# A change to a kernel

A Trainium2 kernel in raw Bass for eight cores. Each change is traced through the code before it is run; then its result is given, and at the end why.

## The inputs

From the reference program:

~~~python
kernel_name = 'mk_dlrm_tower_d1_rec_r8_3e640b'
~~~

The reference program's inputs, by name, type and shape, before any split over the cores:

~~~text
dense_ctx: float32 [2048, 16]
ids: int32 [2048, 32]
tbl_0: float32 [1250, 64]
tbl_1: float32 [1250, 64]
tbl_2: float32 [1000, 64]
tbl_3: float32 [12500, 64]
tbl_4: float32 [125000, 64]
tbl_5: float32 [1250, 64]
tbl_6: float32 [1000, 64]
tbl_7: float32 [1250, 64]
tbl_8: float32 [1250, 64]
tbl_9: float32 [125000, 64]
tbl_10: float32 [1000, 64]
tbl_11: float32 [12500, 64]
tbl_12: float32 [1000, 64]
tbl_13: float32 [1000, 64]
tbl_14: float32 [125000, 64]
tbl_15: float32 [1000, 64]
tbl_16: float32 [1000, 64]
tbl_17: float32 [12500, 64]
tbl_18: float32 [1250, 64]
tbl_19: float32 [1000, 64]
tbl_20: float32 [12500, 64]
tbl_21: float32 [1000, 64]
tbl_22: float32 [1250, 64]
tbl_23: float32 [1000, 64]
tbl_24: float32 [1000, 64]
tbl_25: float32 [1000, 64]
tbl_26: float32 [1250, 64]
tbl_27: float32 [1250, 64]
tbl_28: float32 [12500, 64]
tbl_29: float32 [12500, 64]
tbl_30: float32 [1000, 64]
tbl_31: float32 [1000, 64]
W_top1: float32 [512, 512]
b_top1: float32 [512]
W_top2: float32 [512, 256]
b_top2: float32 [256]
W_top3: float32 [256, 1]
L0_rec_kernel: float32 [64, 496, 64]
~~~

## The kernel

This version passes the check below.

~~~python
from contextlib import ExitStack
import numpy as np
import concourse.bass as bass
from concourse import mybir
F32 = mybir.dt.float32
I32 = mybir.dt.int32
U32 = mybir.dt.uint32
ALU = mybir.AluOpType
ACT = mybir.ActivationFunctionType
CORES = 8
BATCH, FIELDS, DIM, DENSE = 2048, 32, 64, 16
H1, H2 = 512, 256
N = BATCH // CORES
SUBS = N // 128
PAIRS = FIELDS * (FIELDS - 1) // 2
PHASES = FIELDS // 2
Z_BLOCKS = (PAIRS + DENSE) // 128
H1_BLOCKS, H2_BLOCKS = H1 // 128, H2 // 128
T_SLOTS = 3
PROD_SLOTS = 8
Z_BANK_PHASES = (1, 3, 5)
LOOKUP_FIELDS = {0: (2, 6), 2: (10, 12), 4: (13, 15), 6: (16, 19)}
LOOKUP_PHASES = list(LOOKUP_FIELDS)
LOOKUP_CHUNKS = 8
ORDER = [f for f in range(FIELDS) if all(f not in pair for pair in LOOKUP_FIELDS.values())]
for phase, pair in LOOKUP_FIELDS.items():
    ORDER[2 * phase:2 * phase] = pair
def pair_row(r, c):
    r, c = sorted((ORDER[r], ORDER[c]))
    return r * (FIELDS - 1) - r * (r - 1) // 2 + c - r - 1
def units_in_order():
    units = []
    for m in range(1, PHASES):
        left = list(range(m))
        if len(units) % 2:
            units.append((m, left.pop(min(1, m - 1))))
        if len(left) % 2:
            left = left[1:] + left[:1] if left[0] == 0 else left
        units += [(m, k) for k in left]
    return units
UNITS = units_in_order()
TAILS = PHASES // 2
K_COLS = len(UNITS) * 2 * DIM
def unit_col(m, k):
    return (m * (m - 1) // 2 + k) * 2 * DIM
def tail_col(t):
    return K_COLS + t * DIM
def plan():
    items = [(b[0], (a, b), None) for a, b in zip(UNITS[::2], UNITS[1::2])]
    half = max(i for i, item in enumerate(items) if item[0] <= PHASES // 2 - 1) + 1
    items.insert(half, (PHASES // 2 - 1, None, 0))
    items.append((PHASES - 1, None, 1))
    z_rows = [None] * (Z_BLOCKS * 128)
    for i, (_, units, group) in enumerate(items):
        bank, place = divmod(i // 2, 16)
        for q in range(4):
            row = 128 * (2 * bank + i % 2) + 32 * q + 2 * place
            if units is None:
                t = 4 * group + q
                z_rows[row] = pair_row(4 * t, 4 * t + 1)
                z_rows[row + 1] = pair_row(4 * t + 2, 4 * t + 3)
            else:
                m, k = units[q % 2]
                c = 2 * m + q // 2
                z_rows[row] = pair_row(2 * k, c)
                z_rows[row + 1] = pair_row(2 * k + 1, c)
    for j in range(2):
        for q in range(4):
            for e in range(2):
                z_rows[128 * (2 + j) + 32 * q + 30 + e] = PAIRS + 8 * j + 2 * q + e
    assert sorted(z_rows) == list(range(PAIRS + DENSE))
    return items, z_rows
HALVES = (slice(0, 64), slice(64, 128))
ITEM_LIST, Z_ROWS = plan()
ITEMS = len(ITEM_LIST)
FIRST_ITEM = [min(i for i, x in enumerate(ITEM_LIST) if x[0] >= m) for m in range(PHASES)]
POOL_ITEMS = [50, 54, 58]
def one_hots_before(item):
    chunks = [(n, j) for n in (2, 3) for j in range(LOOKUP_CHUNKS)]
    return chunks[4:][2 * item - 2:2 * item] if item else chunks[:4]
def transposed_before(p):
    return max(0, FIRST_ITEM[p] - (0 if p < 5 else 1 if p < 8 else 2))
def transpose_before(item):
    return [p for p in range(1, PHASES) if transposed_before(p) == item]
def gather_after(p, field):
    last = transposed_before(p) - 8
    return last if field else (last + transposed_before(p - 1) - 8) // 2
def by_vector(i):
    return i + 1 - sum(j <= i for j in POOL_ITEMS)
def wait_multiplied(engine, i, vector_sem, pool_sem):
    if i in POOL_ITEMS:
        engine.wait_ge(pool_sem, POOL_ITEMS.index(i) + 1)
    else:
        engine.wait_ge(vector_sem, by_vector(i))
def dlrm_tower(nc, ids, lookup_ids, lookup_rows, tables, lookup_tables, k_phases, k_tails, w1, b1, w2, b2, w3, dense,
               sel_in, ident_in, y_out):
    ctx = ExitStack()
    with ctx:
        def sb(name, shape, dt=F32):
            return ctx.enter_context(nc.sbuf_tensor(name, shape, dt))
        def psum(name, shape):
            return ctx.enter_context(nc.psum_tensor(name, shape, F32))
        def sem(name):
            return ctx.enter_context(nc.semaphore(name))
        k_sb = sb("k_sb", [128, K_COLS + TAILS * DIM])
        idx = sb("idx", [128, PHASES * 2 * SUBS], I32)
        wanted = sb("wanted", [128, len(LOOKUP_PHASES), 2, N], I32)
        row_of = sb("row_of", [128, LOOKUP_CHUNKS])
        stage = sb("stage", [128, PHASES, SUBS, 2, DIM])
        looked_in = sb("looked_in", [128, len(LOOKUP_PHASES), 2, LOOKUP_CHUNKS, DIM])
        e_t = sb("e_t", [128, PHASES, N])
        e_tail = sb("e_tail", [128, TAILS, N])
        prod = sb("prod", [128, PROD_SLOTS // 2, 4, 2, N])
        one_hot = [prod[:, 2 * n:2 * n + 2].rearrange("p a q j n -> p (a q j) n").rearrange(
            "p (c f) n -> p c f n", f=2) for n in range(2)]
        one_hot += [k_sb[:, unit_col(m, 0):unit_col(m, 0) + LOOKUP_CHUNKS * 2 * N].rearrange(
            "p (c f n) -> p c f n", c=LOOKUP_CHUNKS, f=2) for m in (13, 10)]
        t_sb = sb("t_sb", [128, 4, N])
        w1_sb = sb("w1_sb", [128, Z_BLOCKS, H1])
        w2_sb = sb("w2_sb", [128, H1_BLOCKS, H2])
        w3_sb = sb("w3_sb", [128, H2_BLOCKS])
        b1_sb = sb("b1_sb", [128, H1_BLOCKS])
        b2_sb = sb("b2_sb", [128, H2_BLOCKS])
        z_sb = sb("z_sb", [128, Z_BLOCKS, N])
        dense_sb = sb("dense_sb", [128, 2, N])
        h1_sb = sb("h1_sb", [128, H1_BLOCKS, N])
        h2_sb = sb("h2_sb", [128, H2_BLOCKS, N])
        y_sb = sb("y_sb", [1, N])
        sel = sb("sel", [128, 62])
        ident = sb("ident", [128, 128])
        t_ps = psum("t_ps", [128, T_SLOTS, 4, N])
        z_ps = psum("z_ps", [128, 2, N])
        e_ps = psum("e_ps", [128, 2, N])
        ident_loaded = sem("ident_loaded")
        sel_loaded = sem("sel_loaded")
        idx_loaded = sem("idx_loaded")
        rows_loaded = sem("rows_loaded")
        wanted_loaded = [sem(f"wanted_loaded{p}") for p in LOOKUP_PHASES]
        lookups_loaded = [sem(f"lookups_loaded{p}") for p in LOOKUP_PHASES]
        one_hot_ready = sem("one_hot_ready")
        k_loaded = [sem(f"k_loaded{m}") for m in range(PHASES)]
        dense_zeroed = sem("dense_zeroed")
        dense_loaded = sem("dense_loaded")
        mlp_weights_loaded = sem("mlp_weights_loaded")
        gathered = [sem(f"gathered{p}") for p in range(PHASES)]
        transposed = sem("transposed")
        e_t_ready = sem("e_t_ready")
        e_tail_ready = sem("e_tail_ready")
        items_formed = sem("items_formed")
        items_multiplied = sem("items_multiplied")
        items_copied = sem("items_copied")
        pool_multiplied = sem("pool_multiplied")
        items_summed = sem("items_summed")
        z_stored = sem("z_stored")
        h1_formed = sem("h1_formed")
        h1_stored = sem("h1_stored")
        h2_formed = sem("h2_formed")
        h2_stored = sem("h2_stored")
        y_formed = sem("y_formed")
        y_stored = sem("y_stored")
        y_written = sem("y_written")
        def e_out(p):
            return (z_ps if p in Z_BANK_PHASES else e_ps)[:, 0, :]
        def h1_out(n):
            return t_ps[:, 2, n, :]
        def prod_slot(i):
            return prod[:, i // 2 % (PROD_SLOTS // 2), :, i % 2, :]
        def by_pairs(chunks):
            return chunks.rearrange("p (a b) n -> p a b n", b=2)
        def rows_of(i):
            _, units, group = ITEM_LIST[i]
            if units is None:
                return by_pairs(e_tail[:, 4 * group:4 * group + 4, :])
            first, second = units[0][1], units[1][1]
            return e_t[:, first:second + 1:second - first, :].unsqueeze(1).to_broadcast([128, 2, 2, N])
        block = ctx.enter_context(nc.Block())
        @block.gpsimd
        def _(pool):
            nc.gpsimd.memset(dense_sb[:], 0.0).then_inc(dense_zeroed, 1)
            pool.wait_ge(idx_loaded, 16)
            for p in range(PHASES):
                if p in LOOKUP_PHASES:
                    continue
                for field in range(2):
                    if p >= 8:
                        pool.wait_ge(items_formed, gather_after(p, field))
                    elif p >= 5:
                        pool.wait_ge(e_t_ready, p - 3 + field)
                    for sub in range(SUBS):
                        column = (p * 2 + field) * SUBS + sub
                        pool.indirect_dma_start(
                            stage[:, p, sub, field, :], None, tables[2 * p + field],
                            bass.IndirectOffsetOnAxis(
                                ap=idx[:, column:column + 1].bitcast(U32), axis=0),
                        ).then_inc(gathered[p], 16)
            for n, i in enumerate(POOL_ITEMS):
                pool.wait_ge(items_summed, i // 2 * 2 - PROD_SLOTS + 2)
                pool.wait_ge(items_copied, n + 1)
                nc.gpsimd.tensor_tensor(
                    by_pairs(prod_slot(i)), by_pairs(t_sb[:]), rows_of(i), ALU.mult
                ).then_inc(pool_multiplied, 1)
        @block.sync
        def _(sp):
            def load_k(m):
                sp.dma_start(k_sb[:, unit_col(m, 0):unit_col(m, m)], k_phases[m]
                             ).then_inc(k_loaded[m], 16)
            def load_lookup(n):
                sp.dma_start(wanted[:, n], lookup_ids[:, n]).then_inc(wanted_loaded[n], 16)
                sp.dma_start(looked_in[:, n], lookup_tables[n]).then_inc(lookups_loaded[n], 16)
            sp.dma_start(idx[:], ids).then_inc(idx_loaded, 16)
            sp.dma_start(row_of[:], lookup_rows).then_inc(rows_loaded, 16)
            load_lookup(0)
            sp.wait_ge(lookups_loaded[0], 16)
            sp.dma_start(ident[:], ident_in).then_inc(ident_loaded, 16)
            load_lookup(1)
            load_k(1)
            sp.wait_ge(lookups_loaded[1], 16)
            load_k(2)
            load_k(3)
            load_lookup(2)
            load_k(4)
            sp.dma_start(sel[:], sel_in).then_inc(sel_loaded, 16)
            sp.wait_ge(lookups_loaded[2], 16)
            load_lookup(3)
            for m in range(5, 7):
                load_k(m)
            sp.wait_ge(dense_zeroed, 1)
            for q in range(4):
                sp.dma_start(dense_sb[32 * q + 30:32 * q + 32], dense[q]).then_inc(dense_loaded, 16)
            for m in range(7, PHASES):
                sp.wait_ge(e_t_ready, m - 3)
                load_k(m)
                if m == 7:
                    sp.dma_start(k_sb[:, K_COLS:], k_tails).then_inc(k_loaded[0], 16)
            for to, source in ((w1_sb, w1), (w2_sb, w2), (w3_sb, w3), (b1_sb, b1), (b2_sb, b2)):
                sp.dma_start(to[:], source).then_inc(mlp_weights_loaded, 16)
        @block.tensor
        def _(pe):
            def transpose_phase(p):
                before = p - 2 if p in Z_BANK_PHASES else p - 1 if p - 1 not in Z_BANK_PHASES else p - 2
                if before >= 0:
                    pe.wait_ge(e_tail_ready, before + 1)
                if p in LOOKUP_PHASES:
                    look_up(p)
                    return
                pe.wait_ge(gathered[p], 2 * SUBS * 16)
                for sub in range(SUBS):
                    last = nc.tensor.transpose(e_out(p)[:, sub * 128:(sub + 1) * 128],
                                               stage[:, p, sub].rearrange("p f d -> p (f d)"), ident[:])
                last.then_inc(transposed, 1)
            def look_up(p):
                n = LOOKUP_PHASES.index(p)
                pe.wait_ge(lookups_loaded[n], 16)
                for j in range(LOOKUP_CHUNKS):
                    pe.wait_ge(one_hot_ready, n * LOOKUP_CHUNKS + j + 1)
                    for field, here in enumerate(HALVES):
                        last = nc.tensor.matmul(e_out(p)[here], looked_in[:, n, field, j],
                                                one_hot[n][:, j, field],
                                                start=j == 0, stop=j == LOOKUP_CHUNKS - 1)
                last.then_inc(transposed, 1)
            def form(i):
                phase, units, group = ITEM_LIST[i]
                slot = i % T_SLOTS
                pe.wait_ge(e_t_ready, phase + 1)
                if i >= T_SLOTS:
                    wait_multiplied(pe, i - T_SLOTS, items_multiplied, items_copied)
                if units is None:
                    pe.wait_ge(k_loaded[0], 16)
                    for q in range(4):
                        t = 4 * group + q
                        col = tail_col(t)
                        for odd, here in enumerate(HALVES):
                            rows, m = HALVES[1 - odd], 2 * t + odd
                            last = nc.tensor.matmul(t_ps[here, slot, q, :], k_sb[rows, col:col + DIM],
                                                    e_t[rows, m, :], start=q % 2 == 0, stop=q % 2 == 1)
                else:
                    for m in sorted({m for m, _ in units}):
                        pe.wait_ge(k_loaded[m], 16)
                    for b, (m, k) in enumerate(units):
                        col = unit_col(m, k)
                        for a, rows in enumerate(HALVES):
                            last = nc.tensor.matmul(t_ps[:, slot, 2 * a + b, :],
                                                    k_sb[rows, col:col + 2 * DIM], e_t[rows, m, :],
                                                    start=b == 0, stop=b == 1)
                last.then_inc(items_formed, 1)
            def sum_two(i):
                if i == 0:
                    pe.wait_ge(sel_loaded, 16)
                    pe.wait_ge(e_tail_ready, Z_BANK_PHASES[-1] + 1)
                if i == 32:
                    pe.wait_ge(z_stored, 2)
                bank, place = divmod(i // 2, 16)
                selector = sel[:, 30 - 2 * place:62 - 2 * place]
                two = prod[:, i // 2 % (PROD_SLOTS // 2)]
                for j in range(2):
                    wait_multiplied(pe, i + j, items_multiplied, pool_multiplied)
                for q in range(4):
                    last = nc.tensor.matmul(z_ps[32 * q:32 * q + 32], selector, two[:, q],
                                            start=place == 0, stop=place == 15 or i == ITEMS - 2)
                last.then_inc(items_summed, 2)
            def h1_step(n, b, starts):
                return nc.tensor.matmul(h1_out(n), w1_sb[:, b, n * 128:(n + 1) * 128], z_sb[:, b, :],
                                        start=starts and b == 0 and n % 2 == 0,
                                        stop=b == Z_BLOCKS - 1 and n % 2 == 1)
            def h1_first_half(banks):
                for n in banks:
                    for b in range(Z_BLOCKS // 2):
                        h1_step(n, b, True)
            def mlp_end():
                for b in range(Z_BLOCKS // 2, Z_BLOCKS):
                    pe.wait_ge(z_stored, b + 1)
                    for n in range(H1_BLOCKS):
                        last = h1_step(n, b, False)
                        if b == Z_BLOCKS - 1 and n % 2:
                            last.then_inc(h1_formed, 2)
                for b in range(H1_BLOCKS):
                    pe.wait_ge(h1_stored, b + 1)
                    for j in range(H2_BLOCKS):
                        last = nc.tensor.matmul(t_ps[:, 0, 2 * j, :], w2_sb[:, b, j * 128:(j + 1) * 128],
                                                h1_sb[:, b, :], start=b == 0, stop=b == H1_BLOCKS - 1)
                        if b == H1_BLOCKS - 1:
                            last.then_inc(h2_formed, 1)
                for j in range(H2_BLOCKS):
                    pe.wait_ge(h2_stored, j + 1)
                    last = nc.tensor.matmul(t_ps[0:1, 1, 0, :], w3_sb[:, j:j + 1], h2_sb[:, j, :],
                                            start=j == 0, stop=j == H2_BLOCKS - 1)
                last.then_inc(y_formed, 1)
            look_up(0)
            pe.wait_ge(ident_loaded, 16)
            for i in range(ITEMS):
                for p in transpose_before(i):
                    transpose_phase(p)
                form(i)
                if i % 4 == 3 and i > 3:
                    sum_two(i - 7)
                    sum_two(i - 5)
            sum_two(ITEMS - 6)
            sum_two(ITEMS - 4)
            pe.wait_ge(mlp_weights_loaded, 5 * 16)
            pe.wait_ge(items_multiplied, by_vector(ITEMS - 3))
            h1_first_half((0, 1))
            sum_two(ITEMS - 2)
            h1_first_half((2, 3))
            mlp_end()
        @block.vector
        def _(dve):
            def multiply(i):
                if i >= PROD_SLOTS:
                    dve.wait_ge(items_summed, i // 2 * 2 - PROD_SLOTS + 2)
                if ITEM_LIST[i][1] is None:
                    dve.wait_ge(e_tail_ready, ITEM_LIST[i][0] + 1)
                else:
                    dve.wait_ge(e_t_ready, ITEM_LIST[i][0] + 1)
                dve.wait_ge(items_formed, i + 1)
                nc.vector.tensor_tensor(
                    by_pairs(prod_slot(i)), by_pairs(t_ps[:, i % T_SLOTS]), rows_of(i), ALU.mult
                ).then_inc(items_multiplied, 1)
            def one_hot_chunk(n, j):
                for field in range(2):
                    last = nc.vector.tensor_scalar(one_hot[n][:, j, field], wanted[:, n, field],
                                                   row_of[:, j:j + 1], None, ALU.is_equal)
                last.then_inc(one_hot_ready, 1)
            dve.wait_ge(rows_loaded, 16)
            for n in range(2):
                dve.wait_ge(wanted_loaded[n], 16)
                for j in range(LOOKUP_CHUNKS):
                    one_hot_chunk(n, j)
            for i in range(ITEMS):
                for n, j in one_hots_before(i):
                    if j == 0:
                        dve.wait_ge(wanted_loaded[n], 16)
                    one_hot_chunk(n, j)
                if i not in POOL_ITEMS:
                    multiply(i)
            dve.wait_ge(dense_loaded, 4 * 16)
            dve.wait_ge(items_summed, ITEMS)
            for j in range(2):
                nc.vector.tensor_tensor(z_sb[:, 2 + j, :], z_ps[:, j, :], dense_sb[:, j, :], ALU.add
                                        ).then_inc(z_stored, 1)
        @block.scalar
        def _(act):
            def copy_phase(p):
                act.wait_ge(transposed, p + 1)
                nc.scalar.copy(e_t[:, p, :], e_out(p)).then_inc(e_t_ready, 1)
                here = HALVES[p % 2]
                nc.scalar.copy(e_tail[here, p // 2, :], e_out(p)[here]).then_inc(e_tail_ready, 1)
            def copy_item(i):
                n = POOL_ITEMS.index(i)
                act.wait_ge(items_formed, i + 1)
                if n > 0:
                    act.wait_ge(pool_multiplied, n)
                nc.scalar.copy(t_sb[:], t_ps[:, i % T_SLOTS]).then_inc(items_copied, 1)
            def store_first_bank():
                act.wait_ge(items_summed, 32)
                for j in range(2):
                    nc.scalar.copy(z_sb[:, j, :], z_ps[:, j]).then_inc(z_stored, 1)
            def relu(to, source, bias):
                return nc.scalar.activation(to, source, ACT.Relu, bias=bias)
            act.wait_ge(rows_loaded, 16)
            nc.scalar.copy(y_sb[:, 0:1], row_of[0:1, 0:1])
            copy_phase(0)
            for i in range(ITEMS):
                for p in transpose_before(i):
                    copy_phase(p)
                if i in POOL_ITEMS:
                    copy_item(i)
                if i == 36:
                    store_first_bank()
            for n in range(H1_BLOCKS):
                act.wait_ge(h1_formed, n + 1)
                relu(h1_sb[:, n, :], h1_out(n), b1_sb[:, n:n + 1]
                     ).then_inc(h1_stored, 1)
            for j in range(H2_BLOCKS):
                act.wait_ge(h2_formed, j + 1)
                relu(h2_sb[:, j, :], t_ps[:, 0, 2 * j, :], b2_sb[:, j:j + 1]).then_inc(h2_stored, 1)
            act.wait_ge(y_formed, 1)
            nc.scalar.copy(y_sb[:], t_ps[0:1, 1, 0, :]).then_inc(y_stored, 1)
            act.wait_ge(y_stored, 1)
            act.dma_start(y_out, y_sb[:]).then_inc(y_written, 16)
            act.wait_ge(y_written, 16)
def kernel(**inputs):
    from concourse.bass_utils import run_bass_kernel_spmd
    nc = bass.Bass("TRN2", target_bir_lowering=False)
    repeated, per_core = {}, {}
    def declare(name, shape, dtype):
        return nc.dram_tensor(name, shape, mybir.dt.from_np(dtype), kind="ExternalInput").ap()
    def give(name, array):
        repeated[name] = np.ascontiguousarray(array)
        return declare(name, array.shape, array.dtype)
    def give_split(name, array):
        per_core[name] = np.ascontiguousarray(array)
        return declare(name, array.shape[1:], array.dtype)
    ordered = np.asarray(inputs["ids"])[:, ORDER]
    ids = ordered.reshape(CORES, SUBS, 128, FIELDS)
    ids = give_split("ids_in", ids.transpose(0, 2, 3, 1).reshape(CORES, 128, FIELDS * SUBS))
    wanted = ordered[:, [2 * p + field for p in LOOKUP_PHASES for field in range(2)]]
    wanted = wanted.reshape(CORES, 1, N, len(LOOKUP_PHASES), 2).transpose(0, 1, 3, 4, 2)
    wanted = give_split("lookup_ids_in", np.repeat(wanted, 128, axis=1))
    rows = np.arange(128 * LOOKUP_CHUNKS, dtype=np.float32).reshape(128, LOOKUP_CHUNKS)
    rows = give("lookup_rows_in", rows)
    dense = np.asarray(inputs["dense_ctx"]).reshape(CORES, N, 2, 4, 2)
    dense = give_split("dense_in", dense.transpose(0, 3, 4, 2, 1))
    looked_up = [f for pair in LOOKUP_FIELDS.values() for f in pair]
    tables = [None if f in looked_up else give(f"table_{f}", np.asarray(inputs[f"tbl_{f}"])) for f in ORDER]
    lookup_tables = []
    for p, pair in LOOKUP_FIELDS.items():
        both = np.zeros((128, 2, LOOKUP_CHUNKS, DIM), np.float32)
        for field, f in enumerate(pair):
            table = np.asarray(inputs[f"tbl_{f}"]).reshape(-1, LOOKUP_CHUNKS, DIM)
            both[:len(table), field] = table
        lookup_tables.append(give(f"lookup_table_{p}", both))
    k = np.asarray(inputs["L0_rec_kernel"])
    def weights(r, c):
        pair = k[:, pair_row(r, c), :]
        return pair if ORDER[r] < ORDER[c] else pair.T
    k_phases = [None]
    for m in range(1, PHASES):
        halves = [np.concatenate([weights(r, c) for r in range(2 * m)], axis=1) for c in (2 * m, 2 * m + 1)]
        k_phases.append(give(f"k{m}_in", np.concatenate(halves)))
    k_tails = give("k_tails_in", np.concatenate(
        [np.concatenate([weights(4 * t + 3, 4 * t + 2) for t in range(TAILS)], axis=1),
         np.concatenate([weights(4 * t, 4 * t + 1) for t in range(TAILS)], axis=1)]))
    w1 = give("w1_in", np.asarray(inputs["W_top1"])[Z_ROWS].reshape(Z_BLOCKS, 128, H1).transpose(1, 0, 2))
    b1 = give("b1_in", np.asarray(inputs["b_top1"]).reshape(H1_BLOCKS, 128).T)
    w2 = give("w2_in", np.asarray(inputs["W_top2"]).reshape(H1_BLOCKS, 128, H2).transpose(1, 0, 2))
    b2 = give("b2_in", np.asarray(inputs["b_top2"]).reshape(H2_BLOCKS, 128).T)
    w3 = give("w3_in", np.asarray(inputs["W_top3"]).reshape(H2_BLOCKS, 128).T)
    sel = np.zeros((128, 62), np.float32)
    sel[0:64, 30] = 1.0
    sel[64:128, 31] = 1.0
    sel = give("sel_in", sel)
    ident = give("ident_in", np.eye(128, dtype=np.float32))
    y = nc.dram_tensor("y_out", (1, N), F32, kind="ExternalOutput").ap()
    dlrm_tower(nc, ids, wanted, rows, tables, lookup_tables, k_phases, k_tails, w1, b1, w2, b2, w3, dense, sel, ident, y)
    in_maps = [{**repeated, **{name: a[core] for name, a in per_core.items()}} for core in range(CORES)]
    result = run_bass_kernel_spmd(nc, in_maps, core_ids=list(range(CORES)))
    return np.concatenate([result.results[core]["y_out"].reshape(N, 1) for core in range(CORES)])
~~~

## The check

Each version is built for the chip and then run in the instruction-level simulator with its race detector on. The run must end, and the outputs must be finite and agree with the reference within bounds. A version can fail by a data race, a semaphore race, a deadlock, NaN or inf, wrong values, a read of memory that it has not written, or a refusal by the build. The simulator fills memory that was never written with NaN and refuses most reads of bytes that still belong to an earlier tile.

## Change 1, to the kernel above

~~~diff
--- before.py
+++ after.py
@@ -3,6 +3,7 @@
 import concourse.bass as bass
 from concourse import mybir
 F32 = mybir.dt.float32
+F32R = mybir.dt.float32r
 I32 = mybir.dt.int32
 U32 = mybir.dt.uint32
 ALU = mybir.AluOpType
@@ -21,7 +22,9 @@
 Z_BANK_PHASES = (1, 3, 5)
 LOOKUP_FIELDS = {0: (2, 6), 2: (10, 12), 4: (13, 15), 6: (16, 19)}
 LOOKUP_PHASES = list(LOOKUP_FIELDS)
-LOOKUP_CHUNKS = 8
+ROWS = 8
+LOOKED_UP_BEFORE = {0: 0, 2: 0, 4: 2, 6: 5}
+ROUND_AFTER = {1: 1, 3: 2, 5: 3}
 ORDER = [f for f in range(FIELDS) if all(f not in pair for pair in LOOKUP_FIELDS.values())]
 for phase, pair in LOOKUP_FIELDS.items():
     ORDER[2 * phase:2 * phase] = pair
@@ -75,9 +78,6 @@
 ITEMS = len(ITEM_LIST)
 FIRST_ITEM = [min(i for i, x in enumerate(ITEM_LIST) if x[0] >= m) for m in range(PHASES)]
 POOL_ITEMS = [50, 54, 58]
-def one_hots_before(item):
-    chunks = [(n, j) for n in (2, 3) for j in range(LOOKUP_CHUNKS)]
-    return chunks[4:][2 * item - 2:2 * item] if item else chunks[:4]
 def transposed_before(p):
     return max(0, FIRST_ITEM[p] - (0 if p < 5 else 1 if p < 8 else 2))
 def transpose_before(item):
@@ -85,6 +85,9 @@
 def gather_after(p, field):
     last = transposed_before(p) - 8
     return last if field else (last + transposed_before(p - 1) - 8) // 2
+LOOKUP_END = LOOKUP_PHASES[-1] + 1
+JOBS = [job for i in range(ITEMS)
+        for job in [(p, field) for p in LOOKUP_PHASES if LOOKED_UP_BEFORE[p] == i for field in range(2)] + [i]]
 def by_vector(i):
     return i + 1 - sum(j <= i for j in POOL_ITEMS)
 def wait_multiplied(engine, i, vector_sem, pool_sem):
@@ -92,7 +95,7 @@
         engine.wait_ge(pool_sem, POOL_ITEMS.index(i) + 1)
     else:
         engine.wait_ge(vector_sem, by_vector(i))
-def dlrm_tower(nc, ids, lookup_ids, lookup_rows, tables, lookup_tables, k_phases, k_tails, w1, b1, w2, b2, w3, dense,
+def dlrm_tower(nc, ids, lookup_ids, spread_in, counts_in, tables, lookup_tables, k_phases, k_tails, w1, b1, w2, b2, w3, dense,
                sel_in, ident_in, y_out):
     ctx = ExitStack()
     with ctx:
@@ -102,20 +105,27 @@
             return ctx.enter_context(nc.psum_tensor(name, shape, F32))
         def sem(name):
             return ctx.enter_context(nc.semaphore(name))
+        def over(shapes):
+            with ExitStack() as row:
+                return [row.enter_context(nc.sbuf_tensor(name, shape, F32R)) for name, shape in shapes]
         k_sb = sb("k_sb", [128, K_COLS + TAILS * DIM])
         idx = sb("idx", [128, PHASES * 2 * SUBS], I32)
-        wanted = sb("wanted", [128, len(LOOKUP_PHASES), 2, N], I32)
-        row_of = sb("row_of", [128, LOOKUP_CHUNKS])
+        wanted = sb("wanted", [len(LOOKUP_PHASES), 2 * N], I32)
+        wanted_at = sb("wanted_at", [len(LOOKUP_PHASES), 2 * N], I32)
+        wanted_f = sb("wanted_f", [len(LOOKUP_PHASES), 2 * N])
+        spread = sb("spread", [len(LOOKUP_PHASES), len(LOOKUP_PHASES), 128])
+        counts = sb("counts", [128, 1 + ROWS])
+        one_hot = sb("one_hot", [128, len(LOOKUP_PHASES), 2, N], F32R)
+        row_in = sb("row_in", [128, LOOKUP_END * 2 * SUBS], I32)
+        picks = sb("picks", [128, LOOKUP_END * 2 * SUBS, ROWS], I32)
         stage = sb("stage", [128, PHASES, SUBS, 2, DIM])
-        looked_in = sb("looked_in", [128, len(LOOKUP_PHASES), 2, LOOKUP_CHUNKS, DIM])
+        lower, = over([("lower", [128, len(LOOKUP_PHASES), 2, ROWS * DIM])])
+        looked_in = sb("looked_in", [128, len(LOOKUP_PHASES), 2, ROWS * DIM])
         e_t = sb("e_t", [128, PHASES, N])
         e_tail = sb("e_tail", [128, TAILS, N])
         prod = sb("prod", [128, PROD_SLOTS // 2, 4, 2, N])
-        one_hot = [prod[:, 2 * n:2 * n + 2].rearrange("p a q j n -> p (a q j) n").rearrange(
-            "p (c f) n -> p c f n", f=2) for n in range(2)]
-        one_hot += [k_sb[:, unit_col(m, 0):unit_col(m, 0) + LOOKUP_CHUNKS * 2 * N].rearrange(
-            "p (c f n) -> p c f n", c=LOOKUP_CHUNKS, f=2) for m in (13, 10)]
         t_sb = sb("t_sb", [128, 4, N])
+        upper_first, = over([("upper_first", [128, 2, 2, ROWS * DIM])])
         w1_sb = sb("w1_sb", [128, Z_BLOCKS, H1])
         w2_sb = sb("w2_sb", [128, H1_BLOCKS, H2])
         w3_sb = sb("w3_sb", [128, H2_BLOCKS])
@@ -126,6 +136,8 @@
         h1_sb = sb("h1_sb", [128, H1_BLOCKS, N])
         h2_sb = sb("h2_sb", [128, H2_BLOCKS, N])
         y_sb = sb("y_sb", [1, N])
+        upper_last = sb("upper_last", [128, 2, 2, ROWS * DIM], F32R)
+        upper = [upper_first[:, 0], upper_first[:, 1], upper_last[:, 0], upper_last[:, 1]]
         sel = sb("sel", [128, 62])
         ident = sb("ident", [128, 128])
         t_ps = psum("t_ps", [128, T_SLOTS, 4, N])
@@ -134,10 +146,17 @@
         ident_loaded = sem("ident_loaded")
         sel_loaded = sem("sel_loaded")
         idx_loaded = sem("idx_loaded")
-        rows_loaded = sem("rows_loaded")
-        wanted_loaded = [sem(f"wanted_loaded{p}") for p in LOOKUP_PHASES]
+        counts_loaded = sem("counts_loaded")
+        wanted_loaded = sem("wanted_loaded")
+        spread_loaded = sem("spread_loaded")
         lookups_loaded = [sem(f"lookups_loaded{p}") for p in LOOKUP_PHASES]
+        upper_rounded = sem("upper_rounded")
+        lower_formed = sem("lower_formed")
+        wanted_ready = sem("wanted_ready")
+        wanted_spread = sem("wanted_spread")
         one_hot_ready = sem("one_hot_ready")
+        looked_up = sem("looked_up")
+        picked = sem("picked")
         k_loaded = [sem(f"k_loaded{m}") for m in range(PHASES)]
         dense_zeroed = sem("dense_zeroed")
         dense_loaded = sem("dense_loaded")
@@ -161,8 +180,16 @@
         y_written = sem("y_written")
         def e_out(p):
             return (z_ps if p in Z_BANK_PHASES else e_ps)[:, 0, :]
+        def slot_of(job):
+            return JOBS.index(job) % T_SLOTS
+        def spread_out(n):
+            return t_ps[:, 1 + n // 2, n % 2 * 2:n % 2 * 2 + 2, :]
         def h1_out(n):
-            return t_ps[:, 2, n, :]
+            return t_ps[:, slot_of(ITEMS - 3), n, :]
+        def h2_out(j):
+            return t_ps[:, slot_of(ITEMS - 2), 2 * j, :]
+        def y_out_ps():
+            return t_ps[0:1, slot_of(ITEMS - 1), 0, :]
         def prod_slot(i):
             return prod[:, i // 2 % (PROD_SLOTS // 2), :, i % 2, :]
         def by_pairs(chunks):
@@ -205,10 +232,11 @@
                 sp.dma_start(k_sb[:, unit_col(m, 0):unit_col(m, m)], k_phases[m]
                              ).then_inc(k_loaded[m], 16)
             def load_lookup(n):
-                sp.dma_start(wanted[:, n], lookup_ids[:, n]).then_inc(wanted_loaded[n], 16)
                 sp.dma_start(looked_in[:, n], lookup_tables[n]).then_inc(lookups_loaded[n], 16)
             sp.dma_start(idx[:], ids).then_inc(idx_loaded, 16)
-            sp.dma_start(row_of[:], lookup_rows).then_inc(rows_loaded, 16)
+            sp.dma_start(wanted[:], lookup_ids).then_inc(wanted_loaded, 16)
+            sp.dma_start(spread[:], spread_in).then_inc(spread_loaded, 16)
+            sp.dma_start(counts[:], counts_in).then_inc(counts_loaded, 16)
             load_lookup(0)
             sp.wait_ge(lookups_loaded[0], 16)
             sp.dma_start(ident[:], ident_in).then_inc(ident_loaded, 16)
@@ -241,29 +269,46 @@
                 if before >= 0:
                     pe.wait_ge(e_tail_ready, before + 1)
                 if p in LOOKUP_PHASES:
-                    look_up(p)
-                    return
-                pe.wait_ge(gathered[p], 2 * SUBS * 16)
+                    pe.wait_ge(picked, 2 * LOOKUP_PHASES.index(p) + 2)
+                else:
+                    pe.wait_ge(gathered[p], 2 * SUBS * 16)
                 for sub in range(SUBS):
                     last = nc.tensor.transpose(e_out(p)[:, sub * 128:(sub + 1) * 128],
                                                stage[:, p, sub].rearrange("p f d -> p (f d)"), ident[:])
                 last.then_inc(transposed, 1)
-            def look_up(p):
+            def spread_ids():
+                pe.wait_ge(spread_loaded, 16)
+                pe.wait_ge(wanted_ready, 1)
+                for n in range(len(LOOKUP_PHASES)):
+                    nc.tensor.matmul(spread_out(n), spread[:, n], wanted_f[:], start=True, stop=True
+                                     ).then_inc(wanted_spread, 1)
+            def wait_slot(job):
+                at = JOBS.index(job)
+                if at < T_SLOTS:
+                    pe.wait_ge(one_hot_ready, len(LOOKUP_PHASES))
+                elif isinstance(JOBS[at - T_SLOTS], tuple):
+                    p, field = JOBS[at - T_SLOTS]
+                    pe.wait_ge(picked, 2 * LOOKUP_PHASES.index(p) + field + 1)
+                else:
+                    wait_multiplied(pe, JOBS[at - T_SLOTS], items_multiplied, items_copied)
+            def look_up(p, field):
                 n = LOOKUP_PHASES.index(p)
-                pe.wait_ge(lookups_loaded[n], 16)
-                for j in range(LOOKUP_CHUNKS):
-                    pe.wait_ge(one_hot_ready, n * LOOKUP_CHUNKS + j + 1)
-                    for field, here in enumerate(HALVES):
-                        last = nc.tensor.matmul(e_out(p)[here], looked_in[:, n, field, j],
-                                                one_hot[n][:, j, field],
-                                                start=j == 0, stop=j == LOOKUP_CHUNKS - 1)
-                last.then_inc(transposed, 1)
+                wait_slot((p, field))
+                slot = slot_of((p, field))
+                out = [t_ps[:, slot, 2 * sub:2 * sub + 2] for sub in range(SUBS)]
+                rows = [one_hot[:, n, field, sub * 128:(sub + 1) * 128] for sub in range(SUBS)]
+                pe.wait_ge(upper_rounded, 2 * n + field + 1)
+                for sub in range(SUBS):
+                    nc.tensor.matmul(out[sub], rows[sub], upper[n][:, field], start=True, stop=False)
+                pe.wait_ge(lower_formed, 2 * n + field + 1)
+                for sub in range(SUBS):
+                    last = nc.tensor.matmul(out[sub], rows[sub], lower[:, n, field], start=False, stop=True)
+                last.then_inc(looked_up, 1)
             def form(i):
                 phase, units, group = ITEM_LIST[i]
-                slot = i % T_SLOTS
+                slot = slot_of(i)
                 pe.wait_ge(e_t_ready, phase + 1)
-                if i >= T_SLOTS:
-                    wait_multiplied(pe, i - T_SLOTS, items_multiplied, items_copied)
+                wait_slot(i)
                 if units is None:
                     pe.wait_ge(k_loaded[0], 16)
                     for q in range(4):
@@ -316,20 +361,30 @@
                 for b in range(H1_BLOCKS):
                     pe.wait_ge(h1_stored, b + 1)
                     for j in range(H2_BLOCKS):
-                        last = nc.tensor.matmul(t_ps[:, 0, 2 * j, :], w2_sb[:, b, j * 128:(j + 1) * 128],
+                        last = nc.tensor.matmul(h2_out(j), w2_sb[:, b, j * 128:(j + 1) * 128],
                                                 h1_sb[:, b, :], start=b == 0, stop=b == H1_BLOCKS - 1)
                         if b == H1_BLOCKS - 1:
                             last.then_inc(h2_formed, 1)
                 for j in range(H2_BLOCKS):
                     pe.wait_ge(h2_stored, j + 1)
-                    last = nc.tensor.matmul(t_ps[0:1, 1, 0, :], w3_sb[:, j:j + 1], h2_sb[:, j, :],
+                    last = nc.tensor.matmul(y_out_ps(), w3_sb[:, j:j + 1], h2_sb[:, j, :],
                                             start=j == 0, stop=j == H2_BLOCKS - 1)
                 last.then_inc(y_formed, 1)
-            look_up(0)
-            pe.wait_ge(ident_loaded, 16)
+            spread_ids()
             for i in range(ITEMS):
+                for p in LOOKUP_PHASES:
+                    if LOOKED_UP_BEFORE[p] == i and p != 2:
+                        look_up(p, 0)
+                        look_up(p, 1)
+                if i == 0:
+                    pe.wait_ge(ident_loaded, 16)
+                    transpose_phase(0)
+                    transpose_phase(1)
+                    look_up(2, 0)
+                    look_up(2, 1)
                 for p in transpose_before(i):
-                    transpose_phase(p)
+                    if p > 1:
+                        transpose_phase(p)
                 form(i)
                 if i % 4 == 3 and i > 3:
                     sum_two(i - 7)
@@ -353,23 +408,42 @@
                     dve.wait_ge(e_t_ready, ITEM_LIST[i][0] + 1)
                 dve.wait_ge(items_formed, i + 1)
                 nc.vector.tensor_tensor(
-                    by_pairs(prod_slot(i)), by_pairs(t_ps[:, i % T_SLOTS]), rows_of(i), ALU.mult
+                    by_pairs(prod_slot(i)), by_pairs(t_ps[:, slot_of(i)]), rows_of(i), ALU.mult
                 ).then_inc(items_multiplied, 1)
-            def one_hot_chunk(n, j):
+            def form_lower(n):
                 for field in range(2):
-                    last = nc.vector.tensor_scalar(one_hot[n][:, j, field], wanted[:, n, field],
-                                                   row_of[:, j:j + 1], None, ALU.is_equal)
-                last.then_inc(one_hot_ready, 1)
-            dve.wait_ge(rows_loaded, 16)
-            for n in range(2):
-                dve.wait_ge(wanted_loaded[n], 16)
-                for j in range(LOOKUP_CHUNKS):
-                    one_hot_chunk(n, j)
+                    dve.wait_ge(upper_rounded, 2 * n + field + 1)
+                    nc.vector.tensor_tensor(lower[:, n, field], looked_in[:, n, field], upper[n][:, field],
+                                            ALU.subtract).then_inc(lower_formed, 1)
+            def pick(p, field):
+                n = LOOKUP_PHASES.index(p)
+                dve.wait_ge(looked_up, 2 * n + field + 1)
+                column = (2 * p + field) * SUBS
+                shape = [128, SUBS, ROWS, DIM]
+                nc.vector.copy_predicated(
+                    stage[:, p, :, field, :].unsqueeze(2).to_broadcast(shape),
+                    picks[:, column:column + SUBS].unsqueeze(3).to_broadcast(shape),
+                    t_ps[:, slot_of((p, field))].rearrange("p (s a) (b d) -> p s (a b) d", s=SUBS, d=DIM)
+                ).then_inc(picked, 1)
+            dve.wait_ge(wanted_loaded, 16)
+            nc.vector.tensor_scalar(wanted_at[:], wanted[:], 3, None, ALU.arith_shift_right)
+            nc.vector.tensor_copy(wanted_f[:], wanted_at[:]).then_inc(wanted_ready, 1)
+            dve.wait_ge(idx_loaded, 16)
+            dve.wait_ge(counts_loaded, 16)
+            nc.vector.tensor_scalar(row_in[:], idx[:, 0:LOOKUP_END * 2 * SUBS], ROWS - 1, None, ALU.bitwise_and)
+            shape = [128, LOOKUP_END * 2 * SUBS, ROWS]
+            nc.vector.tensor_tensor(picks[:], row_in[:].unsqueeze(2).to_broadcast(shape),
+                                    counts[:, 1:].unsqueeze(1).to_broadcast(shape), ALU.is_equal)
+            for n in range(len(LOOKUP_PHASES)):
+                dve.wait_ge(wanted_spread, n + 1)
+                nc.vector.tensor_scalar(one_hot[:, n], spread_out(n), counts[:, 0:1], None, ALU.is_equal
+                                        ).then_inc(one_hot_ready, 1)
             for i in range(ITEMS):
-                for n, j in one_hots_before(i):
-                    if j == 0:
-                        dve.wait_ge(wanted_loaded[n], 16)
-                    one_hot_chunk(n, j)
+                for p in LOOKUP_PHASES:
+                    if LOOKED_UP_BEFORE[p] == i:
+                        form_lower(LOOKUP_PHASES.index(p))
+                        pick(p, 0)
+                        pick(p, 1)
                 if i not in POOL_ITEMS:
                     multiply(i)
             dve.wait_ge(dense_loaded, 4 * 16)
@@ -389,19 +463,26 @@
                 act.wait_ge(items_formed, i + 1)
                 if n > 0:
                     act.wait_ge(pool_multiplied, n)
-                nc.scalar.copy(t_sb[:], t_ps[:, i % T_SLOTS]).then_inc(items_copied, 1)
+                nc.scalar.copy(t_sb[:], t_ps[:, slot_of(i)]).then_inc(items_copied, 1)
             def store_first_bank():
                 act.wait_ge(items_summed, 32)
                 for j in range(2):
                     nc.scalar.copy(z_sb[:, j, :], z_ps[:, j]).then_inc(z_stored, 1)
+            def round_upper(n):
+                act.wait_ge(lookups_loaded[n], 16)
+                for field in range(2):
+                    nc.scalar.copy(upper[n][:, field], looked_in[:, n, field]).then_inc(upper_rounded, 1)
             def relu(to, source, bias):
                 return nc.scalar.activation(to, source, ACT.Relu, bias=bias)
-            act.wait_ge(rows_loaded, 16)
-            nc.scalar.copy(y_sb[:, 0:1], row_of[0:1, 0:1])
+            act.wait_ge(counts_loaded, 16)
+            nc.scalar.copy(y_sb[:, 0:1], counts[0:1, 0:1])
+            round_upper(0)
             copy_phase(0)
             for i in range(ITEMS):
                 for p in transpose_before(i):
                     copy_phase(p)
+                    if p in ROUND_AFTER:
+                        round_upper(ROUND_AFTER[p])
                 if i in POOL_ITEMS:
                     copy_item(i)
                 if i == 36:
@@ -412,9 +493,9 @@
                      ).then_inc(h1_stored, 1)
             for j in range(H2_BLOCKS):
                 act.wait_ge(h2_formed, j + 1)
-                relu(h2_sb[:, j, :], t_ps[:, 0, 2 * j, :], b2_sb[:, j:j + 1]).then_inc(h2_stored, 1)
+                relu(h2_sb[:, j, :], h2_out(j), b2_sb[:, j:j + 1]).then_inc(h2_stored, 1)
             act.wait_ge(y_formed, 1)
-            nc.scalar.copy(y_sb[:], t_ps[0:1, 1, 0, :]).then_inc(y_stored, 1)
+            nc.scalar.copy(y_sb[:], y_out_ps()).then_inc(y_stored, 1)
             act.wait_ge(y_stored, 1)
             act.dma_start(y_out, y_sb[:]).then_inc(y_written, 16)
             act.wait_ge(y_written, 16)
@@ -434,19 +515,23 @@
     ids = ordered.reshape(CORES, SUBS, 128, FIELDS)
     ids = give_split("ids_in", ids.transpose(0, 2, 3, 1).reshape(CORES, 128, FIELDS * SUBS))
     wanted = ordered[:, [2 * p + field for p in LOOKUP_PHASES for field in range(2)]]
-    wanted = wanted.reshape(CORES, 1, N, len(LOOKUP_PHASES), 2).transpose(0, 1, 3, 4, 2)
-    wanted = give_split("lookup_ids_in", np.repeat(wanted, 128, axis=1))
-    rows = np.arange(128 * LOOKUP_CHUNKS, dtype=np.float32).reshape(128, LOOKUP_CHUNKS)
-    rows = give("lookup_rows_in", rows)
+    wanted = give_split("lookup_ids_in", wanted.reshape(CORES, N, len(LOOKUP_PHASES), 2).transpose(
+        0, 2, 3, 1).reshape(CORES, len(LOOKUP_PHASES), 2 * N))
+    spread = np.repeat(np.eye(len(LOOKUP_PHASES), dtype=np.float32)[:, :, None], 128, axis=2)
+    spread = give("spread_in", spread)
+    counts = np.zeros((128, 1 + ROWS), np.float32)
+    counts[:, 0] = np.arange(128)
+    counts[:, 1:] = np.arange(ROWS)
+    counts = give("counts_in", counts)
     dense = np.asarray(inputs["dense_ctx"]).reshape(CORES, N, 2, 4, 2)
     dense = give_split("dense_in", dense.transpose(0, 3, 4, 2, 1))
     looked_up = [f for pair in LOOKUP_FIELDS.values() for f in pair]
     tables = [None if f in looked_up else give(f"table_{f}", np.asarray(inputs[f"tbl_{f}"])) for f in ORDER]
     lookup_tables = []
     for p, pair in LOOKUP_FIELDS.items():
-        both = np.zeros((128, 2, LOOKUP_CHUNKS, DIM), np.float32)
+        both = np.zeros((128, 2, ROWS * DIM), np.float32)
         for field, f in enumerate(pair):
-            table = np.asarray(inputs[f"tbl_{f}"]).reshape(-1, LOOKUP_CHUNKS, DIM)
+            table = np.asarray(inputs[f"tbl_{f}"]).reshape(-1, ROWS * DIM)
             both[:len(table), field] = table
         lookup_tables.append(give(f"lookup_table_{p}", both))
     k = np.asarray(inputs["L0_rec_kernel"])
@@ -471,7 +556,7 @@
     sel = give("sel_in", sel)
     ident = give("ident_in", np.eye(128, dtype=np.float32))
     y = nc.dram_tensor("y_out", (1, N), F32, kind="ExternalOutput").ap()
-    dlrm_tower(nc, ids, wanted, rows, tables, lookup_tables, k_phases, k_tails, w1, b1, w2, b2, w3, dense, sel, ident, y)
+    dlrm_tower(nc, ids, wanted, spread, counts, tables, lookup_tables, k_phases, k_tails, w1, b1, w2, b2, w3, dense, sel, ident, y)
     in_maps = [{**repeated, **{name: a[core] for name, a in per_core.items()}} for core in range(CORES)]
     result = run_bass_kernel_spmd(nc, in_maps, core_ids=list(range(CORES)))
     return np.concatenate([result.results[core]["y_out"].reshape(N, 1) for core in range(CORES)])
~~~

### Trace

1. The hunks, in order.
- Constants: `LOOKUP_CHUNKS` goes. `ROWS = 8`, `LOOKED_UP_BEFORE`, `ROUND_AFTER`, `LOOKUP_END` and `JOBS` arrive.
- SBUF: `wanted` shrinks to 4 partitions. `wanted_at`, `wanted_f`, `spread`, `counts`, `one_hot`, `row_in`, `picks`, `lower`, `upper_first` and `upper_last` are new; the helper `over` makes aliases.
- Semaphores: eight new names replace `rows_loaded` and the list `wanted_loaded`.
- PSUM: slots of `t_ps` follow `slot_of(job)`; `spread_out`, `h2_out` and `y_out_ps` are named.
- SP: the loads change.
- PE: `spread_ids`, `wait_slot`, and a new `look_up` into `t_ps`, then ordinary transposes for the lookup phases.
- DVE: `form_lower`, `pick`, and a new prologue of shift, cast, mask and compare.
- ACT: `round_upper`.
- Host: new layouts for ids, spread, counts and tables.

2. SBUF space, in bytes per partition. `k_sb` 63488, `idx` 256, three wanted buffers 6144, `spread` 2048, `counts` 36, `one_hot` 8192, `row_in` 112, `picks` 896, `stage` 16384: 97556. `looked_in` 16384, `e_t` 16384, `e_tail` 8192, `prod` 32768, `t_sb` 4096: 175380. `w1_sb` 8192, `w2_sb` 4096, `w3_sb`/`b1_sb`/`b2_sb` 32, `z_sb` 4096, `dense_sb` 2048, `h1_sb` 4096, `h2_sb` 2048, `y_sb` 1024, `upper_last` 8192, `sel` 248, `ident` 512: 209964. The limit is about 208 KiB, so about 2,900 bytes remain, more than a few 32-byte paddings use. `lower` and `upper_first` add nothing, since each is released before the next buffer.

3. Do the aliases corrupt data? `lower` has 4*2*512*4 = 16384 bytes, exactly `looked_in`. `round_upper` reads `looked_in[:, n, field]` and increments `upper_rounded`; `form_lower` waits `2 * n + field + 1` and then subtracts element by element in place. For n=1, field=0 the value is 3, and ACT has made three copies by then. PE reads `lower` only after `lower_formed`. `upper_first` (8192 bytes) lies under `w1_sb` (8192). The `w1` DMA follows `sp.wait_ge(e_t_ready, m - 3)` with m=15, so 12 phases are copied; phase 2's transpose comes after both lookups of n=1. Both aliases close.

4. Slots. The units begin (1,0),(2,1),(2,0),(3,1),(3,0),(3,2), so the item phases are 2,3,3,4,4,5,5,6. `JOBS` is (0,0),(0,1),(2,0),(2,1),0,1,(4,0),(4,1),2,3,4,(6,0),(6,1),5,6 and so on. Slots: 0,1,2,0,1,2,0,1,2,0,1,2,0,1,2. From item 5 on, the index is i+8. Waits: (2,1) needs `picked` 1; item 0 needs 2; item 1 needs 3; (4,0) needs 4; (4,1) needs `items_multiplied` 1; item 3 needs `picked` 5; item 6 needs 7; item 7 needs 8. Middle: item 53 has index 61 and waits for item 50, through `items_copied`. Last: item 61 has slot 69%3=0. Each reuse is behind its last reader.

5. Does the startup cycle close? PE spreads, looks up (0,0) and (0,1), and transposes 0 after `picked` 2, then 1. ACT copies 0 and 1, then `round_upper(1)`; this gives `upper_rounded` 4, which PE needs for (2,0) and (2,1). DVE's `form_lower(1)` waits for the same after its two picks. Transpose 2 needs `picked` 4. Transpose 3 precedes item 1, and ACT rounds n=2 after copying it; the lookup before item 2 uses it. Transpose 5 precedes item 4 and rounds n=3 for item 5. No cycle is found.

6. PSUM. `spread_out(n)` takes banks of slots 1 and 2, one 512-column bank each. The first jobs wait for `one_hot_ready` 4. Each lookup fills two banks, starting each once with `start=True` and then accumulating the lower part. `h1_out` is in slot 67%3=1, guarded by `items_multiplied` for item 59; `h2_out` is in slot 2 and y in slot 0, after all multiplies. No bank conflict is seen.

7. Values. Table row `id//8` holds eight embeddings, and `wanted >> 3` selects the partition. `spread[:, n]` copies row n to 128 partitions. In `pick`, the rearrangement gives sub s and row a*4+b at a stride of 64, matching 512 columns per sub. `picks` columns for p=6, field=1 are 26 and 27 of 28. `upper + lower` restores the table value up to rounding.

8. `copy_predicated` has an output broadcast over eight rows, with one true predicate per element. No seed is written to `stage` for phases 0, 2, 4 and 6. If false lanes wrote the old contents, the last row would undo the pick. The Trainium skill does not say how a false lane behaves, so this is a risk rather than a finding. PSUM data with an SBUF mask is one PSUM tensor input, which is legal. The outputs `[128, 2, 256]` against `[K, 512]` moving operands have equal element counts.

9. The DVE prologue. `tensor_scalar(wanted_at[:], wanted[:], 3, ...)` carries no increment. The next Vector instruction is `tensor_copy(wanted_f[:], wanted_at[:])`, a read of the bytes just written, with no wait between. What orders the read? The Trainium skill's VectorE page states that the DRAIN between Vector operations does not make a same-engine read after write safe; a following copy was measured to read the writer's last columns stale without a semaphore. `wanted_ready` is incremented only by the reader. No line orders the pair.

10. The same shape recurs. `tensor_scalar(row_in[:], ...)` has no increment, and `tensor_tensor(picks[:], row_in[:]...)` follows at once. The two waits on `idx_loaded` and `counts_loaded` stand before both, and they are DMA semaphores. Is `picks` itself ordered before `pick`? It is: later `one_hot_ready` increments pass through PE to `looked_up`. That path does not exist for the two adjacent pairs.

11. Does the previous version hold a counterpart that shows such pairs accepted? Its one-hot chunks read DMA data only, its multiplies read PSUM and ACT output, and ACT's two writes to `y_sb` are separated by increments that return through PE. It gives no evidence either way.

12. Weighing. Slots, aliases, startup and space close. The first fault met is `wanted_at`, written and read by adjacent Vector instructions that no semaphore orders, present on every schedule; `row_in` is the second. The broadcast predicated write ranks third, as possible only. If the detector takes Vector queue order as sufficient, the version most likely passes. The forecast is a data race at `wanted_at`.

Verdict before the run: it fails with a data race (chance of passing: 42 in 100).

### Result

The version was refused by the build.

~~~text
AssertionError: CopyPredicated output 0 (stage): the access pattern [[4096, 128], [128, 2], [0, 8], [1, 64]] ([step, count] pairs, steps in elements) names some elements more than once. No semaphore wait can go between two writes of one instruction, and bass does not define which of them stays (an accumulating DMA loses additions). Name each element once, or split the instruction into several, each waiting for the one before to complete.
  line 559, in kernel: dlrm_tower(nc, ids, wanted, spread, counts, tables, lookup_tables, k_phases, k_tails, w1, b1, w2, b2, w3, dense, sel, ident, y)
  line 400, in dlrm_tower: @block.vector
  line 445, in _: pick(p, 0)
  line 423, in pick: nc.vector.copy_predicated(
~~~

## Trying a fix

The message refuses the output of `nc.vector.copy_predicated` in `pick(p, 0)`. In `[[4096, 128], [128, 2], [0, 8], [1, 64]]`, 4096 is one partition of `stage` (16 phases, 2 subs, 2 fields, 64 values), 128 the step between subs, and `[0, 8]` the dimension that `to_broadcast(shape)` adds for `ROWS`. Each element is thus named eight times by one instruction. Step 8 saw this broadcast but feared only the false lanes. The change's `stage[...].unsqueeze(2).to_broadcast(shape)` set it off. The repair supplies one instruction per row, each naming an element once and waiting for the one before. Row 0 is copied plainly, so `stage` is written before rows 1 to 7 select over it. `picked` then counts eight per field, so both PE waits scale. No other printed output is broadcast.

~~~diff
--- before.py
+++ after.py
@@ -270,5 +270,5 @@
                     pe.wait_ge(e_tail_ready, before + 1)
                 if p in LOOKUP_PHASES:
-                    pe.wait_ge(picked, 2 * LOOKUP_PHASES.index(p) + 2)
+                    pe.wait_ge(picked, ROWS * (2 * LOOKUP_PHASES.index(p) + 2))
                 else:
                     pe.wait_ge(gathered[p], 2 * SUBS * 16)
@@ -289,5 +289,5 @@
                 elif isinstance(JOBS[at - T_SLOTS], tuple):
                     p, field = JOBS[at - T_SLOTS]
-                    pe.wait_ge(picked, 2 * LOOKUP_PHASES.index(p) + field + 1)
+                    pe.wait_ge(picked, ROWS * (2 * LOOKUP_PHASES.index(p) + field + 1))
                 else:
                     wait_multiplied(pe, JOBS[at - T_SLOTS], items_multiplied, items_copied)
@@ -420,10 +420,13 @@
                 dve.wait_ge(looked_up, 2 * n + field + 1)
                 column = (2 * p + field) * SUBS
-                shape = [128, SUBS, ROWS, DIM]
-                nc.vector.copy_predicated(
-                    stage[:, p, :, field, :].unsqueeze(2).to_broadcast(shape),
-                    picks[:, column:column + SUBS].unsqueeze(3).to_broadcast(shape),
-                    t_ps[:, slot_of((p, field))].rearrange("p (s a) (b d) -> p s (a b) d", s=SUBS, d=DIM)
-                ).then_inc(picked, 1)
+                to = stage[:, p, :, field, :]
+                found = t_ps[:, slot_of((p, field))].rearrange("p (s a) (b d) -> p s (a b) d", s=SUBS, d=DIM)
+                nc.vector.tensor_copy(to, found[:, :, 0, :]).then_inc(picked, 1)
+                for row in range(1, ROWS):
+                    dve.wait_ge(picked, ROWS * (2 * n + field) + row)
+                    nc.vector.copy_predicated(
+                        to, picks[:, column:column + SUBS, row].unsqueeze(2).to_broadcast([128, SUBS, DIM]),
+                        found[:, :, row, :]
+                    ).then_inc(picked, 1)
             dve.wait_ge(wanted_loaded, 16)
             nc.vector.tensor_scalar(wanted_at[:], wanted[:], 3, None, ALU.arith_shift_right)
~~~

Each output is now `[128, 2, 64]` without a zero step, and a wait separates every two writes. Field q = 2n + field ends at `picked` 8(q + 1), the value PE now awaits, up to 64. No SBUF is added. The refusal stopped tracing before ACT and before the simulator, so it may hide more: the unordered pairs `wanted_at` to `wanted_f` and `row_in` to `picks` are the main risk, then the integer mask. These keep the chance moderate. Chance of passing: 57 in 100.

The patched version failed with a data race.

~~~text
RaceCondition: Single-core race (core 0)
READ(wanted_at) without proper synchronization with prior op WRITE(wanted_at) which is DVE instruction #1, but this READ is only synchronized with DVE instructions through #0.
Prior Instruction I-1028 : DVE TensorScalarPtr out=[dt.int32@wanted_at_set:[[512, 4], [1, 512]]] in=[dt.int32@wanted_set:[[512, 4], [1, 512]], 3] op0=AluOpType.arith_shift_right reverse0=False op1=AluOpType.bypass reverse1=False apply_transpose=False is_tensor_scalar_addr=False is_scalar_tensor_tensor=False is_tensor_tensor_scan=False negate_second_output=False 
Current Instruction I-1029 : DVE TensorCopy out=[dt.float32@wanted_f_set:[[512, 4], [1, 512]]] in=[dt.int32@wanted_at_set:[[512, 4], [1, 512]]]  update:S[wanted_ready]++1
~~~

### A second try, on top of the first

The first fault is gone: `pick` now builds, and the simulator reached a fault that the refusal hid, the one of steps 9 and 10. DVE #1 is the shift that writes `wanted_at`; it carries no increment. I-1029, the `tensor_copy` into `wanted_f`, reads the same `[[512, 4], [1, 512]]` on the same engine, and is known to follow DVE work only through #0, since `wanted_loaded` is a DMA count. Queue order does not complete the write. The prologue that change 1 added brought this in. The pair `row_in` and `picks` has the same slip: its waits are `idx_loaded` and `counts_loaded`. Each writer must increment a semaphore that its reader awaits. Two new semaphores leave the meaning of `wanted_ready` to PE alone. Reads of `picks` in `pick` are already ordered through `one_hot_ready` and `looked_up`.

~~~diff
--- before.py
+++ after.py
@@ -153,4 +153,6 @@
         upper_rounded = sem("upper_rounded")
         lower_formed = sem("lower_formed")
+        wanted_shifted = sem("wanted_shifted")
+        row_masked = sem("row_masked")
         wanted_ready = sem("wanted_ready")
         wanted_spread = sem("wanted_spread")
@@ -430,9 +432,13 @@
                     ).then_inc(picked, 1)
             dve.wait_ge(wanted_loaded, 16)
-            nc.vector.tensor_scalar(wanted_at[:], wanted[:], 3, None, ALU.arith_shift_right)
+            nc.vector.tensor_scalar(wanted_at[:], wanted[:], 3, None, ALU.arith_shift_right
+                                    ).then_inc(wanted_shifted, 1)
+            dve.wait_ge(wanted_shifted, 1)
             nc.vector.tensor_copy(wanted_f[:], wanted_at[:]).then_inc(wanted_ready, 1)
             dve.wait_ge(idx_loaded, 16)
             dve.wait_ge(counts_loaded, 16)
-            nc.vector.tensor_scalar(row_in[:], idx[:, 0:LOOKUP_END * 2 * SUBS], ROWS - 1, None, ALU.bitwise_and)
+            nc.vector.tensor_scalar(row_in[:], idx[:, 0:LOOKUP_END * 2 * SUBS], ROWS - 1, None, ALU.bitwise_and
+                                    ).then_inc(row_masked, 1)
+            dve.wait_ge(row_masked, 1)
             shape = [128, LOOKUP_END * 2 * SUBS, ROWS]
             nc.vector.tensor_tensor(picks[:], row_in[:].unsqueeze(2).to_broadcast(shape),
~~~

Both adjacent pairs of the prologue now have an increment on the writer and a wait before the reader, and neither wait depends on another engine, so no deadlock is added. Later Vector readers of Vector output wait through PE or through `picked`. What remains is whatever lies behind DVE #1: the aliases `lower` and `upper_first`, the integer mask of `copy_predicated`, and the accuracy of the float32r lookup. Steps 3 to 7 close most of these, so passing is likelier than not. Chance of passing: 77 in 100.

The patched version passed the check.

The pass confirms both repairs together: eight copies per field with waits, and the two prologue waits; no hunk ran alone, and the patched version was not run on a chip. It cures both faults and keeps the change, giving up the single `pick` instruction per field. "Each writer must increment a semaphore that its reader awaits" is too strong: the writer of `picks` carries no increment, and a later increment, passed through PE, orders it.

## Why change 1 failed

The first rule comes from the build's message: an instruction may name each output element once. It judges the access pattern, not the mask, so a `picks` that lets one row through does not help. Before the change no output was broadcast: each one-hot chunk named its elements once, and the lookup summed rows in PSUM.

The second rule comes from the race report and from the Trainium skill's page on VectorE: a read after a write on the Vector engine needs a wait or an explicit drain, because queue order does not make the written data visible. Before the change the Vector prologue compared only DMA data, `wanted` with `row_of`, so no Vector instruction there read another's output.

On a chip. The build refuses this version, so no program exists and nothing reaches a chip.

The trace in hindsight. Step 8 went wrong. It saw "an output broadcast over eight rows", then asked only what a false lane writes and left it as "a risk rather than a finding". Legality was tested for the PSUM input and the matmul shapes, not for this output. Writing out the output's pairs from `.unsqueeze(2).to_broadcast(shape)` would have shown the zero step on a destination. The Trainium skill's page on DMA gives a related rule for DMA destinations; that the builder applies one to `CopyPredicated` is stated by the message.

Step 9 found a real fault, which the first try's run reported. Step 12 went wrong in putting it first, since a build refusal precedes any simulated race. Step 10 holds for both of its findings: `row_in` has the same shape, though no run reported it alone, and the path from `picks` through `one_hot_ready` and `looked_up` was accepted in the passing run. The sums in step 2 and the slots in step 4 recount correctly.

To carry over. When a change broadcasts the output of a predicated copy, write the output's [step, count] pairs out before considering values: a step of 0 with a count above 1 on a destination is refused whatever the mask selects.
